# A change to a kernel

A Trainium2 kernel in raw Bass. Each change is traced through the code before it is run; then its result is given, and at the end why.

## The inputs

From the reference program:

~~~python
kernel_name = 'mk_adj_preln_d1_adj_768_9c093e'
_drawn_inputs = setup_inputs
def setup_inputs(seed: int = 0):
    np.random.seed(seed)
    _w = jnp.asarray
    def _rec_inputs():
        import jax
        import jax.numpy as jnp
        _gk = jax.random.key(seed)
        x = -0.0004039 + 1 * jax.random.normal(jax.random.fold_in(_gk, 1), (128, 64, 768), jnp.float32)
        _a = jax.random.bernoulli(jax.random.fold_in(_gk, 2), 0.0625, (128, 64, 64))
        _af = _a.astype(jnp.float32)
        adj = _af
        return x, adj
    x, adj = _rec_inputs()
    def _L0_gnn_setup():
        import jax, jax.numpy as jnp
        import numpy as np
        B, S, H, L = (32, 512, 768, 2)
        def _layer_norm(z, a, b, eps=0.001):
            mu = jnp.mean(z, axis=-1, keepdims=True)
            sigma = jnp.std(z, axis=-1, keepdims=True, ddof=1)
            return (z - mu) / (sigma + eps) * a + b
        key = jax.random.key(seed)
        ks = jax.random.split(key, 6)
        hidden_state = jax.random.normal(ks[0], (B, S, H), dtype=jnp.float32)
        adjacency_matrix = (jax.random.uniform(ks[1], (B, S, S)) < 0.2).astype(jnp.float32)
        W_left = 0.05 * jax.random.normal(ks[2], (L, H, H), dtype=jnp.float32)
        W_right = 0.05 * jax.random.normal(ks[3], (L, H, H), dtype=jnp.float32)
        W_lin = 0.05 * jax.random.normal(ks[4], (L, H, H), dtype=jnp.float32)
        b_lin = jnp.zeros((L, H), dtype=jnp.float32)
        ln_a = jnp.ones((L, H), dtype=jnp.float32)
        ln_b = jnp.zeros((L, H), dtype=jnp.float32)
        return {'hidden_state': hidden_state, 'adjacency_matrix': adjacency_matrix, 'W_left': W_left, 'W_right': W_right, 'W_lin': W_lin, 'b_lin': b_lin, 'ln_a': ln_a, 'ln_b': ln_b}
    _L0_gnn_all = _L0_gnn_setup()
    _L0_gnn_in = {k: v for k, v in _L0_gnn_all.items() if k in ('W_left', 'W_right', 'W_lin', 'b_lin', 'ln_a', 'ln_b', )}
    del _L0_gnn_all
    return {
        "x": x,
        "adj": adj,
        "L0_gnn_W_left": _L0_gnn_in["W_left"],
        "L0_gnn_W_right": _L0_gnn_in["W_right"],
        "L0_gnn_W_lin": _L0_gnn_in["W_lin"],
        "L0_gnn_b_lin": _L0_gnn_in["b_lin"],
        "L0_gnn_ln_a": _L0_gnn_in["ln_a"],
        "L0_gnn_ln_b": _L0_gnn_in["ln_b"],
    }
def setup_inputs(seed=0):
    import zlib
    import numpy as np
    out = dict(_drawn_inputs(seed))
    spreads = {'L0_gnn_b_lin': (0.0, 0.1), 'L0_gnn_ln_a': (1.0, 0.2), 'L0_gnn_ln_b': (0.0, 0.1)}
    factors = {}
    for name, (base, spread) in spreads.items():
        noise = np.random.default_rng([zlib.crc32(name.encode()), seed]).standard_normal(out[name].shape)
        drawn = base * np.exp(spread * noise) if base else spread * noise
        out[name] = jnp.asarray(drawn.astype(out[name].dtype))
    for name, factor in factors.items():
        out[name] = (out[name] * factor).astype(out[name].dtype)
    return out
~~~

## The kernel

This version passes the check below. Parts that the changes do not touch are left out, as marked.

~~~python
from contextlib import ExitStack
import concourse.bass as bass
from concourse import mybir
F32 = mybir.dt.float32
F32R = mybir.dt.float32r
BF16 = mybir.dt.bfloat16
ALU = mybir.AluOpType
ACT = mybir.ActivationFunctionType
HI, LO = 0, 1
LEFT, RIGHT, LIN = 0, 1, 2
ML, ADJ, MR = 0, 1, 2
PASSES = ((HI, HI), (LO, HI), (HI, LO))
M_BANKS = 2
C_BANKS = 2
TILES = 4
ET_ORDER = (0, 2, 1, 3)
H_SLOTS = (0, 1, 2, 0)
LOADED_BY = {0: (0, 3), 1: (1, 1), 2: (1, 2), 3: (1, 0)}
def m_parts(lead):
    order = [(k, part) for k0 in range(0, lead, 4) for part in range(2) for k in range(k0, min(k0 + 4, lead))]
    return order + [(k, part) for k in range(lead, 12) for part in range(2)]
def m_phase_steps(extra, lead, prepare=()):
    steps = []
    for k, part in m_parts(lead):
        if k < lead:
# ... lines 26 to 39 left out
def with_weights(extra, lead, jobs):
    out = dict(extra)
    free = [key for key in m_parts(lead) if not any(s[0] in "TCW" for s in extra.get(key, []))]
    for key, job in zip(free, jobs):
        out[key] = [("W", *job)] + extra.get(key, [])
    return out
def iteration_steps(has_next, norm_next, norm_after, weights_h=(), weights_m=()):
    w = [[("W", *n)] for n in weights_h] + [[]] * 3
    nxt = (lambda *s: list(s)) if has_next else (lambda *s: [])
    steps = [("H", 0, 0), *w[0], ("H", 0, 1), ("S", 5), *nxt(("T", 0)), ("U", 0), ("U", 1), ("H", 1, 0), *w[1],
             ("EX", 0), ("EX", 1), ("EM", 0), ("U", 2), ("H", 1, 1), ("ET", 0), ("U", 3), ("EX", 2), *nxt(("T", 1)),
             ("EX", 3), ("EM", 2), *nxt(*[("X", 3, 1)] * norm_next),
             ("H", 2, 0), ("C", 0), ("ET", 2), ("EM", 1), ("EM", 3), *nxt(("adj",))]
    if not has_next:
        return steps + [("H", 2, 1), ("ET", 1), ("ET", 3), ("C", 1), ("F", 0), ("H", 3, 0), ("C", 2), ("H", 3, 1), ("F", 1),
                        ("C", 3), ("F", 2), ("F", 3)]
    steps += [("H", 2, 1), ("ET", 1), ("ET", 3), ("T", 2)]
    steps += [("N", 3, 1)] if norm_next else []
    steps += [("H", 3, 0), *w[2], ("H", 3, 1), ("T", 3)]
    extra = {(0, 1): [("C", 1)], (1, 1): [("A",), ("F", 0)], (3, 1): [("C", 2)], (4, 1): [("F", 1)],
             (6, 1): [("C", 3)], (7, 1): [("F", 2)], (8, 1): [("F", 3)]}
    return steps + m_phase_steps(with_weights(extra, 2, weights_m), 2, (0, 1, 2) if norm_after else ())
def regions(groups):
    blocks = range(6)
    sides = [(m, b) for b in blocks for m in (LEFT, RIGHT)]
    lins = [(LIN, b) for b in blocks]
    start = [("X", 0, 1), ("N", 0, 1), ("X", 1, 1), ("N", 1, 1), ("T", 0), ("W", *sides[0]), ("T", 1), ("W", *sides[1]),
# ... lines 67 to 79 left out
    for first, end, looped, steps in parts:
# ... lines 81 to 84 left out
def gnn_kernel(nc, x, adj, w_left, w_right, w_lin, b_lin, ln_a, ln_b, h1, out):
    B, S, _ = adj.shape
    H = x.shape[2]
    L = w_left.shape[0]
    P = 128
    KC = H // P
    HALF = H // 2
    HC = KC // 2
    ROWS = TILES * P
    PER = B * S // ROWS
    GROUPS = L * PER
    M_JOBS = 2 * KC + 2 * TILES
    H_JOB = 2 * KC
    W_JOBS = 3 * KC
    INV_TEMPER = 1.0 / float(H) ** 0.5
    DDOF = H / (H - 1.0)
    EPS_STD, EPS_SUM, EPS_LN = 1e-3, 1e-10, 1e-5
    assert 2 * S == P and H == 2 * HALF and L == 2 and TILES == 4 and KC == 6
    PARTS = regions(GROUPS)
# ... lines 104 to 107 left out
    with ExitStack() as ctx:
        def sb(name, shape, dt):
            return ctx.enter_context(nc.sbuf_tensor(name, shape, dt))
        def sem(name):
            return ctx.enter_context(nc.semaphore(name))
        wt = sb("wt", [P, 3, 2, KC, H], F32R)
        ht = sb("ht", [P, KC, TILES, 2, P], F32R)
        mt = sb("mt", [P, 2, 2, 2, ROWS], F32R)
        hl = sb("hl", [P, 3, 2, H], F32R)
        rows = sb("rows", [P, 3, H], F32)
        side = sb("side", [P, 4, H], F32)
        vec = sb("vec", [P, 3, H], F32)
        ebd = sb("ebd", [P, 2, P], F32)
        et = sb("et", [P, TILES, 2, P], F32R)
        mask = sb("mask", [P, TILES, 3, S], F32)
        uj = sb("uj", [P, 2, 2, S], F32)
        us = sb("us", [P, TILES, S], F32)
        ident = sb("ident", [P, P], F32)
        upper = sb("upper", [P, S], BF16)
        lower = sb("lower", [P, S], BF16)
        powers = sb("powers", [P, 2], F32)
        stats = sb("stats", [P, 2, 6], F32)
        xstats = sb("xstats", [P, 2, 6], F32)
        mom = sb("mom", [P, TILES, 2], F32)
        xmom = sb("xmom", [P, TILES, 2], F32)
        col = sb("col", [P, 9, TILES], F32)
        ESUM, VAR, STD, FLOOR, DEN, SCALE, XVAR, XRSTD, XSHIFT = range(9)
        pm = ctx.enter_context(nc.psum_tensor("pm", [P, M_BANKS, 512], F32))
        pu = ctx.enter_context(nc.psum_tensor("pu", [P, TILES, 4 * P], F32))
        pc = ctx.enter_context(nc.psum_tensor("pc", [P, C_BANKS, 512], F32))
        const_base = sem("const_base")
        const_ready = sem("const_ready")
        vec_loaded = sem("vec_loaded")
        adj_loaded = sem("adj_loaded")
        x_loaded = [sem(f"x_loaded{i}") for i in range(3)]
        res_loaded = [sem(f"res_loaded{i}") for i in range(2)]
        w_loaded = [sem(f"w_loaded{i}") for i in range(4)]
        stored = [sem(f"stored{i}") for i in range(2)]
        m_full = sem("m_full")
        m_hi = sem("m_hi")
        m_clear = sem("m_clear")
# ... lines 149 to 151 left out
        c_clear = sem("c_clear")
        u_full = sem("u_full")
        u_cross = sem("u_cross")
        u_joined = sem("u_joined")
        u_whole = sem("u_whole")
        u_masked = sem("u_masked")
        u_summed = sem("u_summed")
        e_exp = sem("e_exp")
        e_masked = sem("e_masked")
        et_full = sem("et_full")
        et_hi = sem("et_hi")
        et_clear = sem("et_clear")
# ... lines 164 to 182 left out
        def ht_half(t, half, part):
            return ht[:, half * HC:(half + 1) * HC, t, part, :].rearrange("p c (n b) -> p c b n", b=2)
        def by_graph(tiles):
            return tiles.rearrange("p c (b n) -> p c b n", b=2)
        def mt_part(k, part):
            return mt[:, k // 2 % 2, part, k % 2, :].rearrange("p (t b n) -> p t b n", t=TILES, b=2)
        def by_node(bank):
            return bank.rearrange("p (t n b) -> p t b n", t=TILES, b=2)
        def ring_after(part, G, step, halves=2):
            first, _, _, steps, at, grow = part
            jobs = [s for s in steps if s[0] in "TCW"]
            return 2 * grow * (G - first) + 2 * (at + jobs.index(step)) + halves
        def tile_count(G, n, per=1):
            return 4 * per * G + per * n
        def x_load_count(G, t):
            return 32 * G + (32 if t == 3 else 16) if t in (0, 3) else 16 * G + 16
        def w_slot(G, step):
            order = [s for p in PARTS for s in p[3] if s[0] == "W"]
            layer = 0 if G < 0 else 1
            i = order.index(step, W_JOBS * layer)
            if layer == 0:
                return i, i % 4, 16 * (i // 4 + 1)
            i1 = i - W_JOBS
            used = len(range(2 + i1 % 2, W_JOBS, 4))
            return i, 2 + i1 % 2, 16 * (used + i1 // 2 + 1)
        def result(part, t):
            return rows[:, t - 2, :] if part[0] == GROUPS - 1 and t >= 2 else side[:, t % 2, :]
        def wait_from(engine, semaphore, value):
            if isinstance(value, int) and value <= 0:
                return
            engine.wait_ge(semaphore, value)
        def each_part(engine, walk):
            for part in PARTS:
                first, end, looped = part[:3]
                if looped:
                    with engine.Fori(first, end) as G:
                        walk(part, G)
                else:
                    walk(part, first)
        def load_weights(engine, i):
            layer = i // W_JOBS
            _, mat, ob = [s for p in PARTS for s in p[3] if s[0] == "W"][i]
            slot = i % 4 if layer == 0 else 2 + i % 2
            engine.dma_start(side[:, slot, :], weights[mat][layer, ob * P:(ob + 1) * P, :]).then_inc(w_loaded[slot], 16)
        block = ctx.enter_context(nc.Block())
        @block.sync
        def _(sp):
            def load_vectors(layer):
                for i, v in enumerate((b_lin, ln_a, ln_b)):
                    sp.dma_start(vec[:, i, :], v[layer:layer + 1, :].to_broadcast([P, H])).then_inc(vec_loaded, 16)
            def load_adjacency(g):
                for copy in (ADJ, MR):
                    sp.dma_start(mask[:, :, copy, :], adj_group[g]).then_inc(adj_loaded, 16)
            def load_rows(source, g, t):
                sp.dma_start(rows[:, H_SLOTS[t], :], source[bass.ds((g * TILES + t) * P, P), :]).then_inc(
                    x_loaded[H_SLOTS[t]], 16)
            def load_residual(row_tile, t):
                sp.dma_start(side[:, 2 + t % 2, :], x_rows[bass.ds(row_tile * P, P), :]).then_inc(res_loaded[t % 2], 16)
            for t in range(3):
                load_rows(x_rows, 0, t)
# ... lines 243 to 247 left out
            def walk(part, G):
# ... lines 249 to 251 left out
                for step in steps:
                    kind = step[0]
                    if kind == "T":
                        on, t = LOADED_BY[step[1]]
                        g2_first = first + 1 + on
                        if g2_first < GROUPS:
# ... lines 258 to 260 left out
                            else:
                                g2 = G + 1 + on - PER
                                if first < PER:
                                    sp.wait_ge(stored[t % 2], 32 * g2 + 16 * (t // 2) + 16)
                                load_rows(h1, g2, t)
                    if kind == "adj":
                        sp.wait_ge(e_masked, tile_count(G, 4, 2))
                        nxt = 0 if first == PER - 1 else g + 1
                        load_adjacency(nxt)
# ... lines 270 to 272 left out
                    if kind == "F":
                        t = step[1]
                        dest = out_rows if layer else h1
                        sp.wait_ge(f_done, tile_count(G, t + 1))
                        sp.dma_start(dest[bass.ds((g * TILES + t) * P, P), :], result(part, t)).then_inc(stored[t % 2], 16)
                        if layer and (first < GROUPS - 1 or t < 2):
                            load_residual(g * TILES + t + 2, t)
# ... lines 280 to 284 left out
                if first == PER - 1:
                    for t in range(2):
                        sp.wait_ge(stored[t], 32 * PER)
            each_part(sp, walk)
            for t in range(2):
                sp.wait_ge(stored[t], 16 * 2 * GROUPS)
        @block.gpsimd
        def _(pool):
            nc.gpsimd.memset(ident[:], 0.0).then_inc(const_base, 1)
            nc.gpsimd.memset(upper[:], 1.0).then_inc(const_base, 1)
            nc.gpsimd.memset(lower[:], 1.0).then_inc(const_base, 1)
            nc.gpsimd.memset(ebd[:], 0.0).then_inc(const_ready, 1)
            nc.gpsimd.memset(powers[:, 0:1], 0.5).then_inc(const_ready, 1)
            nc.gpsimd.memset(powers[:, 1:2], -0.5).then_inc(const_ready, 1)
            pool.wait_ge(const_base, 3)
            pool.wait_ge(const_ready, 3)
            nc.gpsimd.affine_select(out=ident[:], in_=ident[:], compare_op=ALU.not_equal, fill=1.0, base=0,
                                    pattern=[[1, P]], channel_multiplier=-1).then_inc(const_ready, 1)
            for b in range(2):
                own = slice(b * S, (b + 1) * S)
                pool.wait_ge(const_ready, 4 + 2 * b)
                nc.gpsimd.affine_select(out=upper[own, :], in_=upper[own, :], compare_op=ALU.is_ge, fill=0.0, base=0,
                                        pattern=[[1, S]], channel_multiplier=-1).then_inc(const_ready, 1)
                pool.wait_ge(const_ready, 5 + 2 * b)
                nc.gpsimd.affine_select(out=lower[own, :], in_=lower[own, :], compare_op=ALU.is_gt, fill=0.0, base=0,
                                        pattern=[[-1, S]], channel_multiplier=1).then_inc(const_ready, 1)
            pool.wait_ge(const_ready, 8)
            def walk(part, G):
                first, end, looped, steps, _, _ = part
                for step in steps:
                    kind = step[0]
                    if kind == "C":
                        t = step[1]
                        pool.wait_ge(c_var, tile_count(G, t + 1))
                        nc.gpsimd.tensor_tensor(col[:, STD, t:t + 1], col[:, VAR, t:t + 1], powers[:, 0:1],
                                                ALU.pow).then_inc(c_std, 1)
                    if kind == "X":
                        t = step[1]
                        pool.wait_ge(x_var, tile_count(G + step[2], t + 1))
                        nc.gpsimd.tensor_tensor(col[:, XRSTD, t:t + 1], col[:, XVAR, t:t + 1], powers[:, 1:2],
                                                ALU.pow).then_inc(x_rstd, 1)
            each_part(pool, walk)
        @block.tensor
        def _(pe):
            pe.wait_ge(const_ready, 8)
            def transposes(part, G, step, source):
                for half in range(2):
                    pe.wait_ge(c_clear, ring_after(part, G, step, half - 1) + C_BANKS)
                    for j in range(HC):
                        kc = half * HC + j
                        last = nc.tensor.transpose(pc[:, half, j * P:(j + 1) * P], source[:, kc * P:(kc + 1) * P], ident[:])
                    last.then_inc(c_full, 1)
            def project(k, t0, t1, c0, c1):
                oc, lr = k // 2, k % 2
                for kc in range(c0, c1):
                    for n, (a, b) in enumerate(PASSES):
                        last = nc.tensor.matmul(pm[:, k % M_BANKS, t0 * P:t1 * P], wt[:, lr, a, kc, oc * P:(oc + 1) * P],
                                                ht[:, kc, t0:t1, b, :], start=(kc == 0 and n == 0),
                                                stop=(kc == KC - 1 and n == len(PASSES) - 1))
                return last
            def walk(part, G):
                first, end, looped, steps, _, _ = part
                N = G + 1
                fresh = first in (-1, PER - 1)
                for step in steps:
                    kind = step[0]
                    if kind == "T":
                        t = step[1]
                        if first + 1 < PER:
                            pe.wait_ge(x_norm, tile_count(N, t + 1))
                        else:
                            pe.wait_ge(x_loaded[H_SLOTS[t]], x_load_count(N, t))
                        transposes(part, G, step, rows[:, H_SLOTS[t], :])
                    elif kind == "W":
                        _, slot, count = w_slot(first, step)
                        pe.wait_ge(w_loaded[slot], count)
                        transposes(part, G, step, side[:, slot, :])
                    elif kind == "M":
                        k, t0, t1, c0, c1 = step[1:]
                        if t0 == 0 and c0 == 0:
                            pe.wait_ge(m_clear, M_JOBS * N + k - M_BANKS + 1 + M_BANKS)
                            if fresh:
                                pe.wait_ge(c_clear, ring_after(part, G, ("W", k % 2, k // 2)) + C_BANKS)
                        if k < 2:
                            pe.wait_ge(c_clear, ring_after(part, G, ("T", t1 - 1)) + C_BANKS)
                        last = project(*step[1:])
                        if t1 == TILES and c1 == KC:
                            last.then_inc(m_full, 1)
                    elif kind == "S":
                        oc = step[1]
                        Q = G if oc == KC - 1 else N
                        pe.wait_ge(m_clear, M_JOBS * Q + 2 * oc + 2 + M_BANKS)
                        if oc == 0:
                            pe.wait_ge(mask_ready, 3 * N + 3)
                        for t in range(TILES):
                            for b in range(2):
# ... lines 381 to 385 left out
                            if oc == KC - 1:
                                last.then_inc(u_full, 1)
                    elif kind == "H":
                        t, half = step[1:]
                        j = H_JOB + 2 * t + half
                        pe.wait_ge(m_clear, M_JOBS * G + j - M_BANKS + 1 + M_BANKS)
                        n = 0
                        for kc in range(KC):
                            for a, b in PASSES:
                                last = nc.tensor.matmul(
                                    pm[:, j % M_BANKS, 0:HALF], ht[:, kc, t, a, :],
                                    wt[:, LIN, b, kc, half * HALF:(half + 1) * HALF],
                                    start=(n == 0), stop=(n == 3 * KC - 1))
                                n += 1
                        last.then_inc(m_full, 1)
                    elif kind == "ET":
                        t = step[1]
                        p = ET_ORDER.index(t)
                        pe.wait_ge(e_masked, tile_count(G, p + 1, 2))
                        nc.tensor.transpose(pu[:, t, 0:P], ebd[:, t // 2, :], ident[:]).then_inc(et_full, 1)
                    elif kind == "A":
                        pe.wait_ge(adj_loaded, 32 * N + 32)
                        wait_from(pe, et_clear, tile_count(N, 0))
                        for t in range(TILES):
                            last = nc.tensor.transpose(pu[:, t, 0:P], mask[:, t, ADJ:MR + 1, :].rearrange("p a b -> p (a b)"), ident[:])
                        last.then_inc(a_full, 1)
                    elif kind == "C":
                        t = step[1]
                        pe.wait_ge(et_clear, tile_count(G, ET_ORDER.index(t) + 1))
                        pe.wait_ge(m_clear, M_JOBS * G + H_JOB + 2 * t + 2 + M_BANKS)
                        for half in range(2):
                            pe.wait_ge(c_clear, ring_after(part, G, step, half - 1) + C_BANKS)
                            for n, (a, b) in enumerate(PASSES):
                                last = nc.tensor.matmul(
                                    pc[:, half, 0:HALF], et[:, t, a, :],
                                    hl[:, H_SLOTS[t], b, half * HALF:(half + 1) * HALF], start=(n == 0), stop=(n == 2))
                            last.then_inc(c_full, 1)
                if fresh:
                    pe.wait_ge(c_clear, ring_after(part, G, [s for s in steps if s[0] == "W"][-1]) + C_BANKS)
            each_part(pe, walk)
        @block.scalar
        def _(act):
            def walk(part, G):
                first, end, looped, steps, _, _ = part
                N = G + 1
                layer = 1 if first >= PER else 0
                for step in steps:
                    kind = step[0]
                    if kind in ("T", "W"):
                        for half in range(2):
                            act.wait_ge(c_full, ring_after(part, G, step, half + 1))
                            src = pc[:, half, 0:HALF].rearrange("p (c n) -> p c n", c=HC)
                            if kind == "T":
                                nc.scalar.copy(ht_half(step[1], half, HI), by_graph(src)).then_inc(ht_hi, 1)
                            else:
                                mat, ob = step[1:]
                                dst = wt[:, mat, HI, half * HC:(half + 1) * HC, ob * P:(ob + 1) * P]
                                nc.scalar.copy(dst, src).then_inc(w_hi, 1)
                        if kind == "W":
                            i = w_slot(first, step)[0]
                            on = 4 if i < W_JOBS else 2
                            if i % W_JOBS + on < W_JOBS:
                                load_weights(act, i + on)
                    elif kind == "M" and step[3] == TILES and step[5] == KC:
                        k = step[1]
                        act.wait_ge(m_full, M_JOBS * N + k + 1)
                        nc.scalar.copy(mt_part(k, HI), by_node(pm[:, k % M_BANKS, :])).then_inc(m_hi, 1)
                    elif kind == "H":
                        t, half = step[1:]
                        j = H_JOB + 2 * t + half
                        act.wait_ge(m_full, M_JOBS * G + j + 1)
                        nc.scalar.copy(hl[:, H_SLOTS[t], HI, half * HALF:(half + 1) * HALF],
                                       pm[:, j % M_BANKS, 0:HALF]).then_inc(m_hi, 1)
                    elif kind == "U":
                        t = step[1]
                        wait_from(act, u_summed, tile_count(G, t))
                        act.wait_ge(u_full, tile_count(G, t + 1))
                        for b in range(2):
                            near, far = slice(b * S, (b + 1) * S), slice((1 - b) * S, (2 - b) * S)
                            nc.scalar.copy(uj[near].rearrange("p a m j -> p (a m j)"),
                                           pu[far, t, b * 2 * P:(b + 1) * 2 * P]).then_inc(u_cross, 1)
                    elif kind == "EX":
                        t = step[1]
                        act.wait_ge(u_summed, tile_count(G, t + 1))
                        nc.scalar.activation(us[:, t, :], us[:, t, :], ACT.Exp, scale=INV_TEMPER).then_inc(e_exp, 1)
                    elif kind == "ET":
                        t = step[1]
                        act.wait_ge(et_full, tile_count(G, ET_ORDER.index(t) + 1))
                        nc.scalar.copy(et[:, t, HI, :], pu[:, t, 0:P]).then_inc(et_hi, 1)
                    elif kind == "N":
                        t = step[1]
                        act.wait_ge(x_shift, tile_count(G + step[2], t + 1))
                        row = rows[:, H_SLOTS[t], :]
                        nc.scalar.activation(row, row, ACT.Relu, bias=col[:, XSHIFT, t:t + 1],
                                             scale=col[:, XRSTD, t:t + 1]).then_inc(x_norm, 1)
                    elif kind == "F" and layer == 0:
                        t = step[1]
                        act.wait_ge(f_affine, tile_count(G, t + 1))
                        nc.scalar.activation(side[:, t % 2, :], side[:, t % 2, :], ACT.Relu).then_inc(f_done, 1)
            each_part(act, walk)
        @block.vector
        def _(dve):
            nc.vector.memset(uj[:, HI, LEFT, 0:1], 0.0).then_inc(m_clear, M_BANKS)
            nc.vector.memset(uj[:, HI, RIGHT, 0:1], 0.0).then_inc(c_clear, C_BANKS)
            dve.wait_ge(const_ready, 8)
            def low_part(dst, src, hi):
                return nc.vector.tensor_tensor(dst, src, hi.bitcast(F32), ALU.subtract)
            def walk(part, G):
                first, end, looped, steps, _, _ = part
                N = G + 1
                layer = 1 if first >= PER else 0
                for step in steps:
                    kind = step[0]
                    if kind in ("T", "W"):
                        for half in range(2):
# ... lines 501 to 505 left out
                            else:
# ... lines 507 to 509 left out
                                op = low_part(wt[:, mat, LO, at[0], at[1]], src, wt[:, mat, HI, at[0], at[1]])
                            op.then_inc(c_clear, 1)
                    elif kind == "M" and step[3] == TILES and step[5] == KC:
                        k = step[1]
                        dve.wait_ge(m_hi, M_JOBS * N + k + 1)
                        low_part(mt_part(k, LO), by_node(pm[:, k % M_BANKS, :]), mt_part(k, HI)).then_inc(m_clear, 1)
                    elif kind == "H":
                        t, half = step[1:]
# ... lines 518 to 520 left out
                        low_part(hl[:, H_SLOTS[t], LO, at], pm[:, j % M_BANKS, 0:HALF],
                                 hl[:, H_SLOTS[t], HI, at]).then_inc(m_clear, 1)
                    elif kind == "A":
                        dve.wait_ge(a_full, N + 1)
                        nc.vector.tensor_tensor(mask[:, :, ML, :], mask[:, :, ADJ, :],
                                                upper[:].unsqueeze(1).to_broadcast([P, TILES, S]),
                                                ALU.mult).then_inc(mask_ready, 1)
                        for b in range(2):
                            own = slice(b * S, (b + 1) * S)
                            nc.vector.tensor_tensor(mask[own, :, MR, :], pu[own, :, own],
                                                    lower[own, :].unsqueeze(1).to_broadcast([S, TILES, S]),
                                                    ALU.mult).then_inc(mask_ready, 1)
                    elif kind == "U":
                        t = step[1]
                        if t == 0:
                            dve.wait_ge(mask_ready, 3 * G + 3)
                        dve.wait_ge(u_cross, tile_count(G, t + 1, 2))
                        for b in range(2):
                            near = slice(b * S, (b + 1) * S)
                            both = uj[near].rearrange("p a m j -> p (a m j)")
                            nc.vector.tensor_tensor(both, pu[near, t, b * 2 * P:(b + 1) * 2 * P], both,
                                                    ALU.add).then_inc(u_joined, 1)
                        dve.wait_ge(u_joined, tile_count(G, t + 1, 2))
                        nc.vector.tensor_tensor(uj[:, HI], uj[:, HI], uj[:, LO], ALU.add).then_inc(u_whole, 1)
                        dve.wait_ge(u_whole, tile_count(G, t + 1))
                        nc.vector.tensor_tensor(uj[:, HI], uj[:, HI], mask[:, t, ML:MR + 1:2, :],
                                                ALU.mult).then_inc(u_masked, 1)
                        dve.wait_ge(u_masked, tile_count(G, t + 1))
                        nc.vector.tensor_tensor(us[:, t, :], uj[:, HI, LEFT, :], uj[:, HI, RIGHT, :],
                                                ALU.add).then_inc(u_summed, 1)
                    elif kind == "EM":
                        t = step[1]
                        p = ET_ORDER.index(t)
                        dve.wait_ge(e_exp, tile_count(G, t + 1))
                        if p >= 2:
                            dve.wait_ge(et_full, tile_count(G, p - 1))
                        for b in range(2):
                            own = slice(b * S, (b + 1) * S)
                            nc.vector.tensor_tensor_reduce(
                                out=ebd[own, t // 2, b::2], in0=us[own, t, :], in1=mask[own, t, ADJ, :], scale=1.0,
                                scalar=0.0, op0=ALU.mult, op1=ALU.add,
                                accum_out=col[own, ESUM, t:t + 1]).then_inc(e_masked, 1)
                    elif kind == "ET":
                        t = step[1]
                        dve.wait_ge(et_hi, tile_count(G, ET_ORDER.index(t) + 1))
                        low_part(et[:, t, LO, :], pu[:, t, 0:P], et[:, t, HI, :]).then_inc(et_clear, 1)
                    elif kind == "C":
                        t = step[1]
                        if t == 0:
                            dve.wait_ge(vec_loaded, 48 * (layer + 1))
                        if first < GROUPS - 1 or t < 2:
                            wait_from(dve, stored[t % 2], 32 * G + 16 * (t // 2))
                        context = result(part, t)
                        dve.wait_ge(e_masked, tile_count(G, ET_ORDER.index(t) + 1, 2))
                        for half in range(2):
                            at = slice(half * HALF, (half + 1) * HALF)
                            dve.wait_ge(c_full, ring_after(part, G, step, half + 1))
                            nc.vector.scalar_tensor_tensor(
                                out=context[:, at], in0=vec[:, 0, at], scalar=col[:, ESUM, t:t + 1],
                                in1=pc[:, half, 0:HALF], op0=ALU.mult, op1=ALU.add).then_inc(c_clear, 1)
                        wait_from(dve, c_moments, tile_count(G, t))
                        for half in range(2):
                            dve.wait_ge(c_clear, ring_after(part, G, step, half + 1) + C_BANKS)
                            nc.vector.bn_stats(stats[:, half, :], context[:, half * HALF:(half + 1) * HALF]
                                               ).then_inc(c_stats, 1)
                        dve.wait_ge(c_stats, tile_count(G, t + 1, 2))
                        nc.vector.tensor_scalar(col[:, FLOOR, t:t + 1], col[:, ESUM, t:t + 1], EPS_SUM, EPS_STD,
                                                ALU.add, ALU.mult).then_inc(c_floor, 1)
                        nc.vector.bn_aggr(mom[:, t, :], stats[:].rearrange("p a b -> p (a b)")).then_inc(c_moments, 1)
                        dve.wait_ge(c_moments, tile_count(G, t + 1))
                        nc.vector.tensor_scalar(col[:, VAR, t:t + 1], mom[:, t, 1:2], DDOF, None,
                                                ALU.mult).then_inc(c_var, 1)
                    elif kind == "F":
                        t = step[1]
                        n = tile_count(G, t + 1)
                        row = result(part, t)
                        nc.vector.scalar_tensor_tensor(out=row, in0=row, scalar=mom[:, t, 0:1], in1=vec[:, 1, :],
                                                       op0=ALU.subtract, op1=ALU.mult).then_inc(f_centred, 1)
                        dve.wait_ge(c_std, n)
                        dve.wait_ge(c_floor, n)
                        nc.vector.tensor_tensor(col[:, DEN, t:t + 1], col[:, STD, t:t + 1], col[:, FLOOR, t:t + 1],
                                                ALU.add).then_inc(c_den, 1)
                        dve.wait_ge(c_den, n)
                        nc.vector.reciprocal(col[:, SCALE, t:t + 1], col[:, DEN, t:t + 1]).then_inc(c_scale, 1)
                        dve.wait_ge(c_scale, n)
                        dve.wait_ge(f_centred, n)
                        nc.vector.scalar_tensor_tensor(out=row, in0=row, scalar=col[:, SCALE, t:t + 1],
                                                       in1=vec[:, 2, :], op0=ALU.mult, op1=ALU.add).then_inc(f_affine, 1)
                        if layer:
                            dve.wait_ge(f_affine, n)
                            dve.wait_ge(res_loaded[t % 2], 32 * (G - PER) + 16 * (t // 2) + 16)
                            nc.vector.scalar_tensor_tensor(out=row, in0=row, scalar=0.0, in1=side[:, 2 + t % 2, :],
                                                           op0=ALU.max, op1=ALU.add).then_inc(f_done, 1)
                    elif kind == "X":
                        t = step[1]
                        X = G + step[2]
# ... lines 617 to 621 left out
                        dve.wait_ge(x_stats, tile_count(X, t + 1, 2))
                        nc.vector.memset(col[:, XVAR, t:t + 1], EPS_LN).then_inc(x_eps, 1)
                        nc.vector.bn_aggr(xmom[:, t, :], xstats[:].rearrange("p a b -> p (a b)")).then_inc(x_moments, 1)
                        dve.wait_ge(x_moments, tile_count(X, t + 1))
                        dve.wait_ge(x_eps, tile_count(X, t + 1))
                        nc.vector.tensor_tensor(col[:, XVAR, t:t + 1], xmom[:, t, 1:2], col[:, XVAR, t:t + 1],
                                                ALU.add).then_inc(x_var, 1)
                    elif kind == "N":
                        t = step[1]
                        X = G + step[2]
                        dve.wait_ge(x_rstd, tile_count(X, t + 1))
                        nc.vector.scalar_tensor_tensor(out=col[:, XSHIFT, t:t + 1], in0=xmom[:, t, 0:1], scalar=-1.0,
                                                       in1=col[:, XRSTD, t:t + 1], op0=ALU.mult,
                                                       op1=ALU.mult).then_inc(x_shift, 1)
            each_part(dve, walk)
_INS = ["x", "adj", "L0_gnn_W_left", "L0_gnn_W_right", "L0_gnn_W_lin", "L0_gnn_b_lin", "L0_gnn_ln_a", "L0_gnn_ln_b"]
def kernel(**inputs):
# ... lines 639 to 644 left out
    for name in _INS:
        a = _np.ascontiguousarray(inputs[name])
        arrays[f"in_{name}_dram"] = a
        args.append(nc.dram_tensor(f"in_{name}_dram", a.shape, _mybir.dt.from_np(a.dtype), kind="ExternalInput").ap())
    shape = inputs["x"].shape
    h1 = nc.dram_tensor("h1_dram", (shape[0] * shape[1], shape[2]), _mybir.dt.float32, kind="Internal").ap()
    out = nc.dram_tensor("out_0_dram", shape, _mybir.dt.float32, kind="ExternalOutput").ap()
# ... lines 652 to 655 left out
~~~

## The check

Each version is built for the chip and then run in the instruction-level simulator with its race detector on. The run must end, and the outputs must be finite and agree with the reference within bounds. A version can fail by a data race, a semaphore race, a deadlock, NaN or inf, wrong values, a read of memory that it has not written, or a refusal by the build. The simulator fills memory that was never written with NaN and refuses most reads of bytes that still belong to an earlier tile.

## Change 1, to the kernel above

~~~diff
--- before.py
+++ after.py
@@ -13,7 +13,6 @@
 M_BANKS = 2
 C_BANKS = 2
 TILES = 4
-ET_ORDER = (0, 2, 1, 3)
 H_SLOTS = (0, 1, 2, 0)
 LOADED_BY = {0: (0, 3), 1: (1, 1), 2: (1, 2), 3: (1, 0)}
 def m_parts(lead):
@@ -46,14 +45,13 @@
 def iteration_steps(has_next, norm_next, norm_after, weights_h=(), weights_m=()):
     w = [[("W", *n)] for n in weights_h] + [[]] * 3
     nxt = (lambda *s: list(s)) if has_next else (lambda *s: [])
-    steps = [("H", 0, 0), *w[0], ("H", 0, 1), ("S", 5), *nxt(("T", 0)), ("U", 0), ("U", 1), ("H", 1, 0), *w[1],
-             ("EX", 0), ("EX", 1), ("EM", 0), ("U", 2), ("H", 1, 1), ("ET", 0), ("U", 3), ("EX", 2), *nxt(("T", 1)),
-             ("EX", 3), ("EM", 2), *nxt(*[("X", 3, 1)] * norm_next),
-             ("H", 2, 0), ("C", 0), ("ET", 2), ("EM", 1), ("EM", 3), *nxt(("adj",))]
+    steps = [("H", 0, 0), *w[0], ("H", 0, 1), ("S", 5), ("U", 0), *nxt(("T", 0)), ("H", 1, 0), *w[1], ("EX", 0),
+             ("U", 1), ("H", 1, 1), ("EM", 0), ("ET", 0), ("EX", 1), *nxt(("T", 1)), ("EM", 1), *nxt(("adj",)),
+             *nxt(*[("X", 3, 1)] * norm_next), ("H", 2, 0), ("C", 0), ("ET", 1)]
     if not has_next:
-        return steps + [("H", 2, 1), ("ET", 1), ("ET", 3), ("C", 1), ("F", 0), ("H", 3, 0), ("C", 2), ("H", 3, 1), ("F", 1),
+        return steps + [("H", 2, 1), ("C", 1), ("F", 0), ("H", 3, 0), ("C", 2), ("H", 3, 1), ("F", 1),
                         ("C", 3), ("F", 2), ("F", 3)]
-    steps += [("H", 2, 1), ("ET", 1), ("ET", 3), ("T", 2)]
+    steps += [("H", 2, 1), ("T", 2)]
     steps += [("N", 3, 1)] if norm_next else []
     steps += [("H", 3, 0), *w[2], ("H", 3, 1), ("T", 3)]
     extra = {(0, 1): [("C", 1)], (1, 1): [("A",), ("F", 0)], (3, 1): [("C", 2)], (4, 1): [("F", 1)],
@@ -117,10 +115,9 @@
         rows = sb("rows", [P, 3, H], F32)
         side = sb("side", [P, 4, H], F32)
         vec = sb("vec", [P, 3, H], F32)
-        ebd = sb("ebd", [P, 2, P], F32)
+        ebd = sb("ebd", [P, TILES, P], F32)
         et = sb("et", [P, TILES, 2, P], F32R)
         mask = sb("mask", [P, TILES, 3, S], F32)
-        uj = sb("uj", [P, 2, 2, S], F32)
         us = sb("us", [P, TILES, S], F32)
         ident = sb("ident", [P, P], F32)
         upper = sb("upper", [P, S], BF16)
@@ -132,6 +129,7 @@
         xmom = sb("xmom", [P, TILES, 2], F32)
         col = sb("col", [P, 9, TILES], F32)
         ESUM, VAR, STD, FLOOR, DEN, SCALE, XVAR, XRSTD, XSHIFT = range(9)
+        parted = [side[:, p, 0:8 * S].rearrange("p (t a m j) -> p t a m j", t=2, a=2, m=2) for p in range(2)]
         pm = ctx.enter_context(nc.psum_tensor("pm", [P, M_BANKS, 512], F32))
         pu = ctx.enter_context(nc.psum_tensor("pu", [P, TILES, 4 * P], F32))
         pc = ctx.enter_context(nc.psum_tensor("pc", [P, C_BANKS, 512], F32))
@@ -194,6 +192,8 @@
             return 2 * grow * (G - first) + 2 * (at + jobs.index(step)) + halves
         def tile_count(G, n, per=1):
             return 4 * per * G + per * n
+        def pair_count(G, n, per=1):
+            return 2 * per * G + per * n
         def x_load_count(G, t):
             return 32 * G + (32 if t == 3 else 16) if t in (0, 3) else 16 * G + 16
         def w_slot(G, step):
@@ -399,19 +399,20 @@
                                 n += 1
                         last.then_inc(m_full, 1)
                     elif kind == "ET":
-                        t = step[1]
-                        p = ET_ORDER.index(t)
-                        pe.wait_ge(e_masked, tile_count(G, p + 1, 2))
-                        nc.tensor.transpose(pu[:, t, 0:P], ebd[:, t // 2, :], ident[:]).then_inc(et_full, 1)
+                        p = step[1]
+                        pe.wait_ge(e_masked, pair_count(G, p + 1, 4))
+                        for t in range(2 * p, 2 * p + 2):
+                            last = nc.tensor.transpose(pu[:, t, 0:P], ebd[:, t, :], ident[:])
+                        last.then_inc(et_full, 1)
                     elif kind == "A":
                         pe.wait_ge(adj_loaded, 32 * N + 32)
-                        wait_from(pe, et_clear, tile_count(N, 0))
+                        wait_from(pe, et_clear, pair_count(N, 0))
                         for t in range(TILES):
                             last = nc.tensor.transpose(pu[:, t, 0:P], mask[:, t, ADJ:MR + 1, :].rearrange("p a b -> p (a b)"), ident[:])
                         last.then_inc(a_full, 1)
                     elif kind == "C":
                         t = step[1]
-                        pe.wait_ge(et_clear, tile_count(G, ET_ORDER.index(t) + 1))
+                        pe.wait_ge(et_clear, pair_count(G, t // 2 + 1))
                         pe.wait_ge(m_clear, M_JOBS * G + H_JOB + 2 * t + 2 + M_BANKS)
                         for half in range(2):
                             pe.wait_ge(c_clear, ring_after(part, G, step, half - 1) + C_BANKS)
@@ -457,21 +458,23 @@
                         nc.scalar.copy(hl[:, H_SLOTS[t], HI, half * HALF:(half + 1) * HALF],
                                        pm[:, j % M_BANKS, 0:HALF]).then_inc(m_hi, 1)
                     elif kind == "U":
-                        t = step[1]
-                        wait_from(act, u_summed, tile_count(G, t))
-                        act.wait_ge(u_full, tile_count(G, t + 1))
+                        p = step[1]
+                        wait_from(act, stored[p], 32 * G)
+                        act.wait_ge(u_full, tile_count(G, 2 * p + 2))
                         for b in range(2):
                             near, far = slice(b * S, (b + 1) * S), slice((1 - b) * S, (2 - b) * S)
-                            nc.scalar.copy(uj[near].rearrange("p a m j -> p (a m j)"),
-                                           pu[far, t, b * 2 * P:(b + 1) * 2 * P]).then_inc(u_cross, 1)
+                            nc.scalar.copy(parted[p][near].rearrange("p t a m j -> p t (a m j)"),
+                                           pu[far, 2 * p:2 * p + 2, b * 2 * P:(b + 1) * 2 * P]).then_inc(u_cross, 1)
                     elif kind == "EX":
-                        t = step[1]
-                        act.wait_ge(u_summed, tile_count(G, t + 1))
-                        nc.scalar.activation(us[:, t, :], us[:, t, :], ACT.Exp, scale=INV_TEMPER).then_inc(e_exp, 1)
+                        p = step[1]
+                        pair = us[:, 2 * p:2 * p + 2, :]
+                        act.wait_ge(u_summed, pair_count(G, p + 1))
+                        nc.scalar.activation(pair, pair, ACT.Exp, scale=INV_TEMPER).then_inc(e_exp, 1)
                     elif kind == "ET":
-                        t = step[1]
-                        act.wait_ge(et_full, tile_count(G, ET_ORDER.index(t) + 1))
-                        nc.scalar.copy(et[:, t, HI, :], pu[:, t, 0:P]).then_inc(et_hi, 1)
+                        p = step[1]
+                        pair = slice(2 * p, 2 * p + 2)
+                        act.wait_ge(et_full, pair_count(G, p + 1))
+                        nc.scalar.copy(et[:, pair, HI, :], pu[:, pair, 0:P]).then_inc(et_hi, 1)
                     elif kind == "N":
                         t = step[1]
                         act.wait_ge(x_shift, tile_count(G + step[2], t + 1))
@@ -485,8 +488,8 @@
             each_part(act, walk)
         @block.vector
         def _(dve):
-            nc.vector.memset(uj[:, HI, LEFT, 0:1], 0.0).then_inc(m_clear, M_BANKS)
-            nc.vector.memset(uj[:, HI, RIGHT, 0:1], 0.0).then_inc(c_clear, C_BANKS)
+            nc.vector.memset(us[:, 0, 0:1], 0.0).then_inc(m_clear, M_BANKS)
+            nc.vector.memset(us[:, 0, 1:2], 0.0).then_inc(c_clear, C_BANKS)
             dve.wait_ge(const_ready, 8)
             def low_part(dst, src, hi):
                 return nc.vector.tensor_tensor(dst, src, hi.bitcast(F32), ALU.subtract)
@@ -531,47 +534,48 @@
                                                     lower[own, :].unsqueeze(1).to_broadcast([S, TILES, S]),
                                                     ALU.mult).then_inc(mask_ready, 1)
                     elif kind == "U":
-                        t = step[1]
-                        if t == 0:
+                        p = step[1]
+                        pair = slice(2 * p, 2 * p + 2)
+                        if p == 0:
                             dve.wait_ge(mask_ready, 3 * G + 3)
-                        dve.wait_ge(u_cross, tile_count(G, t + 1, 2))
+                        dve.wait_ge(u_cross, pair_count(G, p + 1, 2))
                         for b in range(2):
                             near = slice(b * S, (b + 1) * S)
-                            both = uj[near].rearrange("p a m j -> p (a m j)")
-                            nc.vector.tensor_tensor(both, pu[near, t, b * 2 * P:(b + 1) * 2 * P], both,
+                            both = parted[p][near].rearrange("p t a m j -> p t (a m j)")
+                            nc.vector.tensor_tensor(both, pu[near, pair, b * 2 * P:(b + 1) * 2 * P], both,
                                                     ALU.add).then_inc(u_joined, 1)
-                        dve.wait_ge(u_joined, tile_count(G, t + 1, 2))
-                        nc.vector.tensor_tensor(uj[:, HI], uj[:, HI], uj[:, LO], ALU.add).then_inc(u_whole, 1)
-                        dve.wait_ge(u_whole, tile_count(G, t + 1))
-                        nc.vector.tensor_tensor(uj[:, HI], uj[:, HI], mask[:, t, ML:MR + 1:2, :],
+                        whole = parted[p][:, :, HI]
+                        dve.wait_ge(u_joined, pair_count(G, p + 1, 2))
+                        nc.vector.tensor_tensor(whole, whole, parted[p][:, :, LO], ALU.add).then_inc(u_whole, 1)
+                        dve.wait_ge(u_whole, pair_count(G, p + 1))
+                        nc.vector.tensor_tensor(whole, whole, mask[:, pair, ML:MR + 1:2, :],
                                                 ALU.mult).then_inc(u_masked, 1)
-                        dve.wait_ge(u_masked, tile_count(G, t + 1))
-                        nc.vector.tensor_tensor(us[:, t, :], uj[:, HI, LEFT, :], uj[:, HI, RIGHT, :],
+                        dve.wait_ge(u_masked, pair_count(G, p + 1))
+                        nc.vector.tensor_tensor(us[:, pair, :], whole[:, :, LEFT, :], whole[:, :, RIGHT, :],
                                                 ALU.add).then_inc(u_summed, 1)
                     elif kind == "EM":
-                        t = step[1]
-                        p = ET_ORDER.index(t)
-                        dve.wait_ge(e_exp, tile_count(G, t + 1))
-                        if p >= 2:
-                            dve.wait_ge(et_full, tile_count(G, p - 1))
-                        for b in range(2):
-                            own = slice(b * S, (b + 1) * S)
-                            nc.vector.tensor_tensor_reduce(
-                                out=ebd[own, t // 2, b::2], in0=us[own, t, :], in1=mask[own, t, ADJ, :], scale=1.0,
-                                scalar=0.0, op0=ALU.mult, op1=ALU.add,
-                                accum_out=col[own, ESUM, t:t + 1]).then_inc(e_masked, 1)
+                        p = step[1]
+                        dve.wait_ge(e_exp, pair_count(G, p + 1))
+                        for t in range(2 * p, 2 * p + 2):
+                            for b in range(2):
+                                own = slice(b * S, (b + 1) * S)
+                                nc.vector.tensor_tensor_reduce(
+                                    out=ebd[own, t, b::2], in0=us[own, t, :], in1=mask[own, t, ADJ, :], scale=1.0,
+                                    scalar=0.0, op0=ALU.mult, op1=ALU.add,
+                                    accum_out=col[own, ESUM, t:t + 1]).then_inc(e_masked, 1)
                     elif kind == "ET":
-                        t = step[1]
-                        dve.wait_ge(et_hi, tile_count(G, ET_ORDER.index(t) + 1))
-                        low_part(et[:, t, LO, :], pu[:, t, 0:P], et[:, t, HI, :]).then_inc(et_clear, 1)
+                        p = step[1]
+                        pair = slice(2 * p, 2 * p + 2)
+                        dve.wait_ge(et_hi, pair_count(G, p + 1))
+                        low_part(et[:, pair, LO, :], pu[:, pair, 0:P], et[:, pair, HI, :]).then_inc(et_clear, 1)
                     elif kind == "C":
                         t = step[1]
                         if t == 0:
                             dve.wait_ge(vec_loaded, 48 * (layer + 1))
-                        if first < GROUPS - 1 or t < 2:
-                            wait_from(dve, stored[t % 2], 32 * G + 16 * (t // 2))
+                        if t >= 2 and first < GROUPS - 1:
+                            dve.wait_ge(stored[t % 2], 32 * G + 16)
                         context = result(part, t)
-                        dve.wait_ge(e_masked, tile_count(G, ET_ORDER.index(t) + 1, 2))
+                        dve.wait_ge(e_masked, tile_count(G, TILES, 2))
                         for half in range(2):
                             at = slice(half * HALF, (half + 1) * HALF)
                             dve.wait_ge(c_full, ring_after(part, G, step, half + 1))
~~~

### Trace

1. Hunks in order.
- `ET_ORDER` goes.
- `iteration_steps`: U, EX, EM, ET now number pairs (0, 1). T0 follows U0, and "adj" moves before H(2,0).
- `ebd` grows from 2 to 4 blocks, and `uj` goes.
- `parted[p]` is a view of `side[:, p, 0:512]`, shaped (t a m j).
- `pair_count` is new.
- PE: ET does two transposes per increment; A and C wait on `et_clear` by pairs.
- ACT: U waits on `stored[p]` and copies two banks; EX and ET act on pairs.
- DVE: the start memsets move to `us`; U, EM, ET act on pairs; C drops the `stored` wait for t<2 and waits for all of `e_masked`.

2. Space and bounds. `ebd` adds 2·128·4 = 1024 bytes per partition and `uj` gives back 2·2·64·4 = 1024, so the net is zero. `8 * S` = 512 of 768 columns, and 2·2·2·64 = 512, so the view fits exactly.

3. Semaphore counts per group.
- `u_cross`: two copies per pair, waits at 4G+2(p+1).
- `u_joined`: the same.
- `u_whole`, `u_masked`, `u_summed`, `e_exp`: one per pair, waits at 2G+p+1.
- `e_masked`: 2 tiles × 2 halves = 4 per pair. PE waits `pair_count(G, p + 1, 4)` = 8G+4(p+1), DVE's C waits 8G+8, and SP's unchanged adj wait is also 8G+8.
- `et_full`, `et_hi`, `et_clear`: one per pair. A waits 2N, and C waits 2G+t//2+1.
- `u_full` stays at 4 per group, and act waits 4G+2p+2.

At G=0 the last EM gives 8, at G=1 it gives 16, at G=31 it gives 256. No printed wait keeps an old scale.

4. Does the ring numbering break? `ring_after` counts only T, C, W in `steps`. Their old order was w0, T0, w1, T1, C0, T2, w2, T3, and the new one is identical. H order is unchanged too, so the `m_clear` arithmetic holds.

5. Who else owns `side[:, 0]` and `side[:, 1]` when act writes `parted[p]`? There are three users.
- Weights: `w_slot` gives layer 0 slots i%4 only for `G < 0`, and layer 1 slots 2 and 3. Every layer 0 slot was read by PE transposes after `w_loaded`, and PE reaches `("S", 5)` of G=0 later. `u_full` therefore follows those reads, which closes G=0, where the `stored` wait is skipped as 0.
- Results: the stores of group G-1 add 16 for t=p and 16 for t=p+2, so `wait_from(act, stored[p], 32 * G)` demands all of them. At G=1 that is 32; at G=16, 512; at G=31, 992. The total at that point can be no more, so the full count means the data was read.
- Residuals use slots 2 and 3.

6. C at t=0 and t=1 no longer waits on `stored`. Is its write into `side[:, t % 2]` ordered after the previous store? Act waits 32G, then copies and raises `u_cross`; DVE waits `u_cross` in U before C. That chain covers both slots, and also t<2 of the last group. For t>=2, `dve.wait_ge(stored[t % 2], 32 * G + 16)` covers the store of t-2 in the same group; the last group uses `rows` there.

7. Could C0 overwrite `parted` while U still reads it? The Trainium skill says on its VectorE page that program order alone does not make the engine's own read-after-write safe, so a semaphore should be looked for here too. C waits `e_masked` at 8G+8. Each EM follows `e_exp`, which follows `u_summed`, the last read of that pair's `parted`. Both pairs are included, so C(1) into slot 1 is also closed. The old per-tile wait would not have covered pair 1; the changed one does.

8. Within U on DVE each step waits: `u_joined`, `u_whole`, `u_masked`. The add reads `both` on partitions 0–63 and 64–127; act's two copies wrote all 512 columns of each half, so nothing unwritten is read. Act needs no `u_summed` wait before U1, since `parted[1]` is another slot.

9. PSUM. `pu` tile t is one 2 KiB bank. Act U0 reads banks 0 and 1 after both matmul groups. DVE reads them only after both `u_cross` increments. Act U1 is on banks 2 and 3, and PE may still be writing those only before `u_full` 4G+4. ET p writes its two banks after `e_masked` of p, hence after `u_joined` of p; act waits the second transpose, DVE waits `et_hi`. A waits 2N `et_clear` before rewriting all four banks. No pair of engines shares a bank. Reading several banks in one instruction is stated as allowed on trn2 by the Trainium skill's advanced-details page.

10. Operand shapes. The mask multiply has `mask[:, pair, ML:MR + 1:2, :]`, free strides 192, 128, 1: three free dims. Is that too many for the instruction? `by_node` in `low_part` already gives `tensor_tensor` three uncollapsible free dims (128, 1, 2), so the form is accepted. The other pair operands have two or collapse. Start partitions of the SBUF inputs match within each instruction.

11. `ebd` reuse: EM of G+1 writes `ebd[own, t, b::2]` without an `et_full` wait. DVE waited `et_hi` in ET of G, which act raised after `et_full`; so the transpose had read it. The memset clears all of `ebd`, so off-block columns stay zero. `us` and ESUM rewrites come after C's `e_masked` wait and the later waits of C and F.

12. The adj load overwrites ADJ and MR. `e_masked` 8G+8 follows the EM reads of ADJ, and through `u_masked` and `u_summed` both mask multiplies. Moving it earlier is safe.

13. Start memsets on `us[:, 0, 0:1]`: the first `u_summed` write follows PE's wait on `m_clear` and `c_clear`, then `u_full` and `u_cross`. Ordered.

14. Deadlock walk.
- Act: U0, T0, H10, EX0, U1, H11, ET0, EX1, T1, H20, ET1.
- DVE: U0, T0, H10, U1, H11, EM0, ET0, T1, EM1, H20, C0, ET1.
- PE: S5, T0, H10, H11, ET0, T1, H20, C0, ET1.

EX0 needs DVE U0, which is earlier; EM0 needs EX0; PE ET0 needs EM0; act ET0 needs PE ET0; EX1 needs U1; EM1 needs EX1. C0 on PE needs `et_clear` 2G+1 from ET0, before DVE reaches C0. All edges point backwards in `steps`. The new act wait on `stored` needs SP's F of G-1, issued in SP's previous walk, whose `f_done` comes from act's or DVE's previous walk. No cycle.

15. Parts of `regions`, `m_phase_steps` and `walk` are left out, so any hidden use of the removed names cannot be checked; the printed lines leave none.

16. Forecast: no fault was found. The riskiest new access is act's write into `side[:, p]` through `parted`. It is closed by `wait_from(act, stored[p], 32 * G)` before it and by C's `e_masked` wait at 8G+8 after it. The version should pass.

Verdict before the run: it passes the check (chance of passing: 88 in 100).

### Result

The version passed the check.

## Why change 1 passed

A near version failed with a data race:

~~~text
PsumBankConflict: PSUM bank conflict (core 0): DVE READ(pu) and the earlier Activation READ(pu) both use PSUM bank 2, partitions 0-31, and nothing orders them: the earlier instruction is Activation instruction #81 and engine DVE is only synchronized with Activation instructions through #80.
Prior Instruction I-5283 : ACT TensorCopy out=[dt.float32@side_set+196608:[[3072, 64], [1, 512]]] in=[dt.float32@pu_set+256:[[2048, 64], [512, 2], [1, 256]]]  update:S[u_cross]++1
[cut]
~~~

From that version to this one:

~~~diff
--- before.py
+++ after.py
@@ -539,8 +539,8 @@
                         if p == 0:
                             dve.wait_ge(mask_ready, 3 * G + 3)
+                        dve.wait_ge(u_cross, pair_count(G, p + 1, 2))
                         for b in range(2):
                             near = slice(b * S, (b + 1) * S)
                             both = parted[p][near].rearrange("p t a m j -> p t (a m j)")
-                            dve.wait_ge(u_cross, pair_count(G, p, 2) + b + 1)
                             nc.vector.tensor_tensor(both, pu[near, pair, b * 2 * P:(b + 1) * 2 * P], both,
                                                     ALU.add).then_inc(u_joined, 1)
~~~

The easiest place to break is the pair of `u_cross` copies against the DVE add in U. For b=0 Activation reads `pu` partitions 64–127, columns 0–255. For b=1 it reads partitions 0–63, columns 256–511, in the same two banks. The DVE add for b=0 reads partitions 0–63. So that add shares bank and quadrants with the second copy, not the first. This version puts `dve.wait_ge(u_cross, pair_count(G, p + 1, 2))` ahead of the b loop, so both copies are complete before either add.

The near version waited `pair_count(G, p, 2) + b + 1` inside the loop: 1 for b=0 at G=0, p=0. The message names Activation's read at `pu_set+256` over 64 partitions, writing from `side_set+196608`. That is 64 × 3072, so it is the b=1 copy, and the clash is in partitions 0–31. DVE was synchronized only through #80, and the copy is #81. The columns differ, but the rule, in the message and on the Trainium skill's PSUM page, goes by bank and quadrant, reads against reads included. The page reports an error status and wrong data for such collisions on trn2.

The other new sharing, `parted` in `side`, is held by `wait_from(act, stored[p], 32 * G)` before the copies and by C's `e_masked` wait after the last reads.

The trace in hindsight. The forecast was right. Step 9 decided it: "DVE reads them only after both `u_cross` increments", which is exactly what the near version lacked. It did not spell out that the b=0 add meets the b=1 copy in partitions 0–63. Step 7 has one false sentence, "The old per-tile wait would not have covered pair 1". C(1), which writes slot 1, had `ET_ORDER.index(1)` = 2, so its old wait was 8G+6. Pair 0 supplies only 8G+4, so that wait already needed EM1, hence pair 1's `u_summed`. The conclusion of the step stands, since 8G+8 covers both pairs. Step 5's weight ownership rests partly on the left-out `regions`, as does step 15. The pass settles, in the simulator, the doubts about operand shapes and deadlock.

To carry over. When a PSUM hand-off between two engines has crossed partition halves, match each wait to the copy that reads the same bank and quadrant as well as to the copy that fills the same destination half. Disjoint columns and two reads do not exempt it.
